# A change to a kernel

A Trainium2 kernel in raw Bass. Each change is traced through the code before it is run; then its result is given, and at the end why.

## The inputs

From the reference program:

~~~python
kernel_name = 'mk_flamingo_gated_d4_seqx_r4_b9c0dd'
~~~

The reference program's inputs, by name, type and shape:

~~~text
x: float32 [4, 1024, 256]
ctx_768: float32 [4, 77, 192]
mask_BxS2_bk0: bool [4, 77]
g_xattn: float32 [4]
g_ffn: float32 [4]
L0_xattn_ln_x_g: float32 [192]
L0_xattn_ln_x_b: float32 [192]
L0_xattn_ln_l_g: float32 [256]
L0_xattn_ln_l_b: float32 [256]
L0_xattn_qn_g: float32 [64]
L0_xattn_kn_g: float32 [64]
L0_xattn_Wq: float32 [256, 256]
L0_xattn_Wkv: float32 [512, 192]
L0_xattn_Wlkv: float32 [512, 256]
L0_xattn_Wo: float32 [256, 256]
L0_xattn_bo: float32 [256]
L0_ffn_router_w: float32 [256, 8]
L0_ffn_router_b: float32 [8]
L0_ffn_expert_w: float32 [8, 256, 256]
L0_ffn_expert_b: float32 [8, 256]
L1_xattn_Wq: float32 [256, 256]
L1_xattn_bq: float32 [256]
L1_xattn_Wk: float32 [192, 256]
L1_xattn_bk: float32 [256]
L1_xattn_Wv: float32 [192, 256]
L1_xattn_bv: float32 [256]
L1_xattn_Wo: float32 [256, 256]
L1_xattn_bo: float32 [256]
L1_ffn_gate_w: float32 [256, 8]
L1_ffn_w1: float32 [8, 256, 128]
L1_ffn_w2: float32 [8, 128, 256]
L1_ffn_w3: float32 [8, 256, 128]
L2_xattn_Wq: float32 [256, 1024]
L2_xattn_Wkv: float32 [192, 2048]
L2_xattn_Wproj: float32 [1024, 256]
L2_xattn_bproj: float32 [256]
L2_ffn_kernel: float32 [256, 256]
L2_ffn_bias: float32 [256]
L2_ffn_a: float32 [256, 16]
L2_ffn_b: float32 [16, 256]
L3_xattn_Wq: float32 [256, 256]
L3_xattn_bq: float32 [256]
L3_xattn_Wk: float32 [192, 256]
L3_xattn_bk: float32 [256]
L3_xattn_Wv: float32 [192, 256]
L3_xattn_bv: float32 [256]
L3_xattn_W1: float32 [256, 512]
L3_xattn_b1: float32 [512]
L3_xattn_W2: float32 [512, 256]
L3_xattn_b2: float32 [256]
L3_ffn_router_w: float32 [8, 256]
L3_ffn_w1: float32 [8, 256, 1024]
L3_ffn_b1: float32 [8, 1024]
L3_ffn_w2: float32 [8, 1024, 256]
L3_ffn_b2: float32 [8, 256]
~~~

## The kernel

This version passes the check below. Parts that the changes do not touch are left out, as marked.

~~~python
from contextlib import ExitStack, contextmanager
import concourse.bass as bass
from concourse import mybir
F32 = mybir.dt.float32
BF16 = mybir.dt.bfloat16
U8 = mybir.dt.uint8
U32 = mybir.dt.uint32
ALU = mybir.AluOpType
ACT = mybir.ActivationFunctionType
AX = mybir.AxisListType
P = 128
B, S, D = 4, 1024, 256
T = S // P
DK = D // P
BLK = 512
NB = S // BLK
TB = BLK // P
M = 77
# ... lines 19 to 21 left out
H0, DH0 = 4, 64
H1, DH1 = 16, 16
H2, DH2 = 16, 64
G = DK
HG = H1 // G
# ... lines 27 to 44 left out
def flamingo_kernel(nc, a, out, upto=8):
    ctx = ExitStack()
    with ctx:
        named = []
        def sb(name, shape, dt=F32, stack=ctx):
            named.append(name)
            name = name if stack is ctx else f"{name}_{len(named)}"
            return stack.enter_context(nc.sbuf_tensor(name, shape, dt))
# ... lines 53 to 55 left out
        def bank(i, n=512):
            return psum[:, 512 * i:512 * i + n]
# ... lines 58 to 64 left out
        def stage(name, count):
# ... lines 66 to 70 left out
                def _(sp):
                    sp.sem_clear(range(old[0].num, old[-1].num + 1))
# ... lines 73 to 76 left out
        ident = sb("ident", [P, P])
# ... lines 78 to 82 left out
        tg = sb("tg", [P, 8])
        neg_half = sb("neg_half", [P, 16])
        rank = sb("rank", [P, T, E])
# ... lines 86 to 92 stand in the diff
        prob = sb("prob", [P, B * T])
        taken = sb("taken", [P, E])
        x = sb("x", [P, T, D])
        xn = sb("xn", [P, T, D])
        xT = sb("xT", [P, DK, S])
# ... lines 98 to 107 left out
        w0_o = wsb("w0_o", [P, DK, D])
# ... lines 109 to 118 left out
        w2_q = wsb("w2_q", [P, DK, H2 * DH2])
        w2_kv = wsb("w2_kv", [P, 2, 2 * H2 * DH2])
        w2_o = wsb("w2_o", [P, H2 * DH2 // P, D])
# ... lines 122 to 138 left out
        def loaded(eng, group):
            eng.wait_ge(*loads[group])
# ... lines 141 to 145 left out
        with stage("prepare", 9) as (block, (zeroed, selected, tanhed, maxed, absmax, scaled,
# ... lines 147 to 179 left out
            def _(pool):
# ... lines 181 to 198 left out
                def choose(ap, op, value, base, pattern, mult):
                    pool.affine_select(out=ap, in_=ap, compare_op=op, fill=value, base=base, pattern=pattern,
                                       channel_multiplier=mult).then_inc(selected, 1)
                choose(ident[:, :], ALU.not_equal, 1.0, 0, [[-1, P]], 1)
                choose(upper[:, :], ALU.is_ge, 0.0, 0, [[1, P]], -1)
                choose(head_of_feature[:, :], ALU.is_ge, 0.0, 0, [[-DH1, HG]], 1)
# ... lines 205 to 211 stand in the diff
                pool.wait_ge(maxed, 1)
                pool.partition_all_reduce(kscale[:, 1:2], kscale[:, 0:1], P,
                                          bass.bass_isa.ReduceOp.max).then_inc(absmax, 1)
            @block.scalar
            def _(act):
                loaded(act, "cols")
                act.activation(tg[:, :], cols[:, COLS["gates"]:COLS["gates"] + 8], ACT.Tanh).then_inc(tanhed, 1)
            @block.vector
            def _(dve):
                dve.memset(zeros[:, :, :], 0.0).then_inc(cleared, 1)
# ... lines 222 to 244 left out
        def tiles_of(c):
            return range(c * TB, (c + 1) * TB)
        def tok(t):
            return slice(t * P, (t + 1) * P)
        def blk(c):
            return slice(c * BLK, (c + 1) * BLK)
# ... lines 251 to 285 left out
                def _(pe):
                    for c in range(NB):
                        for t in tiles_of(c):
                            pe.wait_ge(normed, T * (rounds - 1) + t + 1)
                            for k in range(DK):
                                pe.transpose(bank(DK * c + k)[:, tok(t % TB)], xn[:, t, tok(k)],
                                             ident[:, :]).then_inc(turned, 1)
# ... lines 293 to 302 left out
        def project_stage(name, o_tok, w, group, chunks, gate, c0=0, count=T):
            with stage(name, 4) as (block, (turned, evac, summed, updated)), ExitStack() as tmp:
                oT = sb("oT", [P, 2, chunks, P], stack=tmp)
# ... lines 306 to 327 left out
                def _(act):
                    for t in range(count):
                        act.wait_ge(turned, chunks * (t + 1))
                        if t >= 2:
                            act.wait_ge(summed, t - 1)
                        for i in range(per):
                            n = min(4, chunks - 4 * i)
                            act.activation(oT[:, t % 2, 4 * i:4 * i + n, :],
                                           bank(per * (t % 2) + i, n * P).rearrange("p (k q) -> p k q", q=P),
                                           ACT.Copy).then_inc(evac, 1)
                @block.vector
                def _(dve):
                    for t in range(count):
# ... lines 341 to 346 stand in the diff
                c_tok = sb("c_tok", [M, C], stack=tmp)
                c_nrm = sb("c_nrm", [M, C], stack=tmp)
# ... lines 349 to 384 left out
                def _(pool):
                    pool.wait_ge(stated, 2)
                    pool.tensor_scalar(rs[:, 0:1], mv[:, 1:2], EPS, None, ALU.add).then_inc(added, 1)
                    pool.wait_ge(added, 1)
                    pool.tensor_tensor(rs[:, 1:2], rs[:, 0:1], neg_half[0:M, 0:1], ALU.pow).then_inc(powed, 1)
                @block.tensor
                def _(pe):
                    pe.wait_ge(cs, 16)
                    pe.transpose(bank(0, M), c_tok[:, 0:P], ident[0:M, 0:M])
                    pe.transpose(bank(1, M)[0:C1, :], c_tok[:, P:C], ident[0:M, 0:M]).then_inc(turned, 1)
                    pe.wait_ge(normed, 1)
                    pe.transpose(bank(2, M), c_nrm[:, 0:P], ident[0:M, 0:M])
                    pe.transpose(bank(3, M)[0:C1, :], c_nrm[:, P:C], ident[0:M, 0:M]).then_inc(turned, 1)
                @block.scalar
                def _(act):
                    act.wait_ge(turned, 1)
                    act.activation(ctxT[:, 0, :], bank(0, M), ACT.Copy).then_inc(evac, 1)
                    act.activation(ctxT[0:C1, 1, :], bank(1, M)[0:C1, :], ACT.Copy).then_inc(evac, 1)
                    act.wait_ge(turned, 2)
                    act.activation(cnT[:, 0, :], bank(2, M), ACT.Identity, bias=col("ln_x_b", 0),
                                   scale=col("ln_x_g", 0)).then_inc(evac, 1)
                    act.activation(cnT[0:C1, 1, :], bank(3, M)[0:C1, :], ACT.Identity,
                                   bias=col("ln_x_b", 1)[0:C1, :], scale=col("ln_x_g", 1)[0:C1, :]).then_inc(evac, 1)
        NK0 = T + 1
        KEYS0 = S + M
        def key_rows(j):
            return P if j < T else M
# ... lines 412 to 422 stand in the diff
                @block.tensor
                def _(pe):
                    loaded(pe, "w0")
                    def turn_tile(j):
# ... lines 427 to 434 left out
                        mm.then_inc(turned, 1)
# ... lines 436 to 464 left out
                def _(act):
                    def evacuate(j):
# ... lines 467 to 469 left out
                        if j < T:
                            act.activation(qT[:, :, tok(j)], both[:, 0:DK, :], ACT.Identity,
                                           scale=col("qn_g"), bias=0.0)
                        for i in range(2):
                            r = slice(DH0 * i, DH0 * (i + 1))
                            op = act.activation(kT[r, i::2, j * P:j * P + n], both[r, DK:2 * DK, :], ACT.Identity,
                                                scale=col("kn_g")[r, :], bias=0.0)
                        op.then_inc(evac, 1)
                    for j in range(NK0):
                        n = key_rows(j)
                        lo = 0 if j < T else D
                        act.wait_ge(qk_done, j + 1)
                        if j >= 2:
# ... lines 483 to 490 stand in the diff
                    evacuate(NK0 - 2)
                    evacuate(NK0 - 1)
                @block.vector
                def _(dve):
                    def scale_tile(j):
# ... lines 496 to 498 left out
                        if j >= 2:
                            dve.wait_ge(turned, j - 1)
                        dve.tensor_tensor(qk[0:n, j % 2, h * DH0:].rearrange("p (h d) -> p h d", d=DH0),
                                          qk_bank(j)[0:n, h * DH0:].rearrange("p (h d) -> p h d", d=DH0),
                                          ri[0:n, j, h:].unsqueeze(2).to_broadcast([n, 2 * H0 - h, DH0]),
                                          ALU.mult).then_inc(normed, 1)
                    def bf_tile(j):
                        n = key_rows(j)
                        dve.wait_ge(evac, j + 1)
                        if j < T:
                            dve.tensor_copy(qTb[:, :, tok(j)], qT[:, :, tok(j)])
# ... lines 510 to 516 stand in the diff
                        dve.wait_ge(squared, j + 1)
                        dve.tensor_reduce(ss[0:n, j, h:], sq[0:n, j % 2, h * DH0:].rearrange("p (h d) -> p h d", d=DH0),
                                          AX.X, ALU.add).then_inc(summed, 1)
# ... lines 520 to 527 left out
                def _(pool):
                    for i in range(2):
                        pool.memset(kT[DH0 * (1 - i):DH0 * (2 - i), i::2, :], 0.0).then_inc(cleared, 1)
                    pool.wait_ge(cleared, 2)
                    for j in range(NK0):
                        n = key_rows(j)
                        h = 0 if j < T else H0
                        pool.wait_ge(summed, j + 1)
                        pool.tensor_scalar(fl[0:n, j, h:], ss[0:n, j, h:], 1.0 / DH0, 1e-16, ALU.mult,
                                           ALU.max).then_inc(floored, 1)
# ... lines 538 to 551 stand in the diff
                    return divmod(u, NB)
                def ring(u, j):
                    return bank(3 + (u * R + j + 1) % 3)
                @block.tensor
                def _(pe):
                    def score_max(u, q):
# ... lines 558 to 560 left out
                        if u * TB + q:
                            pe.wait_ge(maxed, u * TB + q)
# ... lines 563 to 578 left out
                    def turn_max(u):
                        pe.wait_ge(maxed, TB * (u + 1))
                        bank_free(u, -1)
                        for q in range(TB):
                            mm = pe.transpose(ring(u, -1)[0:1, tok(q)], mx[:, u % 2, q:q + 1], ident[:, :])
                        mm.then_inc(turned, 1)
                    def scores(u, j):
                        h, c = unit(u)
                        w = key_rows(j)
                        if j == 0:
                            pe.wait_ge(shifted, u + 1)
# ... lines 590 to 592 left out
                        pe.matmul(ring(u, j)[0:w, :], ones_bf[0:1, 0:w], shift[:, u % 2, :],
                                  start=False, stop=True).then_inc(sdone, 1)
                    def values(u, j):
                        h = unit(u)[0]
                        n = u * NK0 + j
                        w = key_rows(j)
# ... lines 599 to 609 stand in the diff
                    for n in range(UNITS * NK0 + 2):
                        u, j = divmod(n, NK0)
                        if u < UNITS:
                            scores(u, j)
# ... lines 614 to 620 left out
                def _(act):
                    for n in range(UNITS * NK0):
                        u, j = divmod(n, NK0)
                        w = key_rows(j)
# ... lines 625 to 631 stand in the diff
                def _(dve):
                    def find_shift(u):
                        for q in range(TB):
                            dve.wait_ge(scored, u * TB + q + 1)
                            dve.tensor_reduce(mx[:, u % 2, q:q + 1], psum[:, 0:KEYS0], AX.X,
                                              ALU.max).then_inc(maxed, 1)
                        dve.wait_ge(turned, u + 1)
                        dve.tensor_scalar(shift[:, u % 2, :], ring(u, -1)[0:1, :], -1.0, None,
                                          ALU.mult).then_inc(shifted, 1)
# ... lines 641 to 651 stand in the diff
                        if u + 1 < UNITS:
                            find_shift(u + 1)
                        outputs(u)
# ... lines 655 to 672 left out
        def moe0_stage():
            with stage("moe0", 10) as (block, (logged, centred, exped, step, weighted, turned, wt_ready,
# ... lines 675 to 722 left out
                def _(dve):
                    chain = chained(dve, step)
                    total, inverse, best, order, gate = (s1[:, i, :] for i in range(5))
# ... lines 726 to 847 left out
                    def update(t):
                        dve.wait_ge(down, PAIRS * (t + 1))
                        dve.scalar_tensor_tensor(out=x[:, t, :], in0=bank(5 + t % 2, D), scalar=tg[:, 5:6],
                                                 in1=x[:, t, :], op0=ALU.mult, op1=ALU.add).then_inc(updated, 1)
# ... lines 852 to 894 left out
                def _(act):
                    for i in range(G * NB):
                        g, c = divmod(i, NB)
                        act.wait_ge(q_done, i + 1)
                        act.activation(qT[:, g, blk(c)], bank(i % 2), ACT.Identity,
                                       bias=col(bq, g)).then_inc(q_evac, 1)
# ... lines 901 to 922 left out
                def _(pool):
                    for g in range(G):
                        pool.tensor_copy(vbig[:, :, g, DH1::DH1 + 1], head_of_row[:, :, :])
                    for i in range(G * NB):
                        g, c = divmod(i, NB)
                        pool.wait_ge(q_evac, i + 1)
                        pool.tensor_copy(qTb[:, g, blk(c)], qT[:, g, blk(c)])
        def small_shift_stage(name, qTb, kbdb, shift, clip):
            with stage(name, 5) as (block, (scored, maxed, capped, turned, shifted)), ExitStack() as tmp:
                mx = sb("mx", [P, T, H1], stack=tmp)
# ... lines 933 to 966 left out
                def _(act):
                    for c in range(NB):
                        act.wait_ge(turned, c + 1)
                        act.activation(shift[:, blk(c)], bank(6 + c)[0:H1, :], ACT.Copy,
                                       scale=-1.0).then_inc(shifted, 1)
# ... lines 972 to 974 left out
                pt = sb("pt", [P, NPT, BLK], stack=tmp)
                rc = sb("rc", [P, 2, TB, HG], stack=tmp)
# ... lines 977 to 1036 left out
        def clipped_attend_stage(name, qT, kbd, vbig, shift, o_tok):
            with stage(name, 7) as (block, (sdone, clipped, shifted, edone, pv, recd, ok)), ExitStack() as tmp:
                NPT = 4
                sc = sb("sc", [P, NPT, BLK], stack=tmp)
                pt = sb("pt", [P, NPT, BLK], stack=tmp)
                rc = sb("rc", [P, 2, TB, HG], stack=tmp)
# ... lines 1043 to 1049 left out
                def _(pe):
                    def scores(n):
# ... lines 1052 to 1059 left out
                    def values(n):
# ... lines 1061 to 1066 left out
                        for q in range(TB):
                            mm = pe.matmul(bank(4 + 2 * (u % 2) + q // 2)[:, VW * (q % 2):VW * (q % 2 + 1)],
                                           pt[0:w, n % NPT, tok(q)], vbig[0:w, ch, g, :],
                                           start=(ch == 0 and q % 2 == 0), stop=(ch == len(CH) - 1),
                                           skip_group_check=True)
# ... lines 1072 to 1078 left out
                def _(act):
                    for n in range(NB * N):
# ... lines 1081 to 1085 left out
                        act.activation(pt[0:w, n % NPT, :], sc[0:w, n % NPT, :], ACT.Exp,
                                       scale=float(DH1) ** -0.5).then_inc(edone, 1)
                @block.vector
                def _(dve):
# ... lines 1090 to 1104 left out
                    def subtract(n):
                        w = CH[where(n)[2]][1]
                        dve.wait_ge(clipped, n + 1)
                        dve.tensor_tensor(sc[0:w, n % NPT, :], sc[0:w, n % NPT, :], bank(2 + n % 2)[0:w, :],
                                          ALU.add).then_inc(shifted, 1)
                    for n in range(total):
                        w = CH[where(n)[2]][1]
                        dve.wait_ge(sdone, n + 1)
                        if n >= NPT:
                            dve.wait_ge(edone, n - NPT + 1)
# ... lines 1115 to 1118 left out
                        if n >= len(CH) + 3 and (n - 3) % len(CH) == 0:
                            normalise((n - 3) // len(CH) - 1)
                    subtract(total - 1)
# ... lines 1122 to 1128 stand in the diff
                    for j in range(KC2):
                        for kc, r in enumerate((P, C1)):
                            mm = pe.matmul(bank(j // 4)[:, (j % 4) * M:(j % 4 + 1) * M], w2_kv[0:r, kc, tok(j)],
                                           ctxT[0:r, kc, :], start=(kc == 0), stop=(kc == 1))
                    mm.then_inc(k_done, 1)
                    for i in range(2):
                        for kc, r in enumerate((P, C1)):
                            mm = pe.matmul(bank(2 + i)[0:M, :], ctxT[0:r, kc, :],
                                           w2_kv[0:r, kc, H2 * DH2 + 512 * i:H2 * DH2 + 512 * (i + 1)],
                                           start=(kc == 0), stop=(kc == 1))
                        mm.then_inc(v_done, 1)
                @block.scalar
# ... lines 1141 to 1251 stand in the diff
                @block.tensor
                def _(pe):
                    loaded(pe, "lora")
# ... lines 1255 to 1259 left out
                    for t in range(T):
                        if t >= 4:
                            pe.wait_ge(updated, t - 3)
# ... lines 1263 to 1268 left out
                def _(act):
                    for c in range(NB):
                        act.wait_ge(a_done, c + 1)
                        act.activation(lowT[:, c, :], bank(c)[0:16, :], ACT.Copy).then_inc(a_evac, 1)
                @block.vector
                def _(dve):
                    for t in range(T):
                        dve.wait_ge(summed, t + 1)
                        dve.scalar_tensor_tensor(out=x[:, t, :], in0=bank(2 + t % 4, D), scalar=tg[:, 6:7],
                                                 in1=x[:, t, :], op0=ALU.mult, op1=ALU.add).then_inc(updated, 1)
        def mlp3_stage(o_tok):
            with stage("mlp3", 6) as (block, (turned, evac, h_done, h_evac, summed, updated)), ExitStack() as tmp:
                oT = sb("oT", [P, DK, S], stack=tmp)
# ... lines 1282 to 1324 left out
                def _(dve):
                    for t in range(T):
                        dve.wait_ge(summed, t + 1)
                        dve.scalar_tensor_tensor(out=x[:, t, :], in0=bank(6 + t % 2, D), scalar=tg[:, 3:4],
                                                 in1=x[:, t, :], op0=ALU.mult, op1=ALU.add).then_inc(updated, 1)
# ... lines 1330 to 1335 left out
                before = sb("before", [P, T + 1, E], stack=tmp)
                cum = sb("cum", [P, T, E], stack=tmp)
                s1 = sb("s1", [P, 8, T], stack=tmp)
                to = sb("to", [P, T], U32, stack=tmp)
                @block.sync
                def _(sp):
                    sp.dma_start(residual.rearrange("(b t p) d -> b p t d", p=P, t=T)[bass.ds(b, 1)]
                                 .rearrange("o p t d -> p (o t) d"), x[:, :, :]).then_inc(saved, 16)
                    sp.wait_ge(saved, 16)
# ... lines 1345 to 1357 left out
                def _(act):
                    act.wait_ge(centred, 1)
                    act.activation(ex[:, :, :], lg[:, :, :], ACT.Exp).then_inc(exped, 1)
# ... lines 1361 to 1398 left out
                def _(pool):
                    pool.wait_ge(placed, 1)
                    for t in range(T):
                        pool.indirect_dma_start(out=slots_in, out_offset=bass.IndirectOffsetOnAxis(
                            ap=to[:, t:t + 1], axis=0), in_=xn[:, t, :], in_offset=None,
                            bounds_check=SLOTS - 1, oob_is_err=False).then_inc(sent, 16)
                    pool.wait_ge(sent, b * (16 * T) + 16 * T)
# ... lines 1406 to 1453 left out
                def _(act):
                    for n in range(2 * FC):
                        half, f = divmod(n, FC)
                        act.wait_ge(up_done, n + 1)
                        act.activation(hT[:, f, half * HALF:(half + 1) * HALF], bank(4 + n % 2, HALF), ACT.Gelu,
                                       bias=b1[:, f:f + 1]).then_inc(gelued, 1)
# ... lines 1460 to 1468 left out
        def expert_loads(sp, e, buf, loading):
            w1, w2, b1, b2, tk = buf
# ... lines 1471 to 1503 left out
                def _(pool):
                    pool.wait_ge(indexed, 1)
                    for t in range(T):
                        pool.indirect_dma_start(out=got[:, t, :], out_offset=None, in_=slots_out,
                                                in_offset=bass.IndirectOffsetOnAxis(ap=idx[:, t:t + 1], axis=0),
                                                bounds_check=SLOTS - 1, oob_is_err=True).then_inc(fetched[t], 16)
# ... lines 1510 to 1513 left out
        with nc.Fori(0, B) as b:
# ... lines 1515 to 1517 left out
            with ExitStack() as tmp:
                qT = sb("qT0", [P, DK, S], stack=tmp)
# ... lines 1520 to 1529 stand in the diff
            if upto > 2:
                norm_stage("norm2", bias_row="bo1")
                with ExitStack() as tmp:
# ... lines 1533 to 1538 left out
                norm_stage("norm3")
                moe1_stage()
# ... lines 1541 to 1557 stand in the diff
            if upto > 6:
                norm_stage("norm6", bias_row="b2_3")
                with ExitStack() as tmp:
# ... lines 1561 to 1571 left out
                    def _(sp):
                        sp.dma_start(out.rearrange("(b t p) d -> b p t d", p=P, t=T)[bass.ds(b, 1)]
                                     .rearrange("o p t d -> p (o t) d"), x[:, :, :]).then_inc(dumped, 16)
                        sp.wait_ge(dumped, 16)
                        for group in loads:
                            loaded(sp, group)
# ... lines 1578 to 1588 left out
                    def _(sp):
                        expert_loads(sp, 0, bufs[0], loading)
                        sp.wait_ge(loading, 16 * 5)
# ... lines 1592 to 1641 left out
~~~

## The check

Each version is built for the chip and then run in the instruction-level simulator with its race detector on. The run must end, and the outputs must be finite and agree with the reference within bounds. A version can fail by a data race, a semaphore race, a deadlock, NaN or inf, wrong values, a read of memory that it has not written, or a refusal by the build. The simulator fills memory that was never written with NaN and refuses most reads of bytes that still belong to an earlier tile. The race detector takes semaphore waits and drains, with what follows from them, as order. Queue order serves between TensorE's matmuls and transposes, except in the row-tile case below; on another engine it does not order a compute instruction's write after an earlier compute instruction's read, whatever the distance. It also counts as data races, when nothing orders them, two engines on one PSUM bank and 32-partition quadrant, reads included; two matmuls from different row tiles of one tiling mode into one bank and quadrant; and two Pool instructions in which different Q7 cores both read or both write the same 16 partitions, the cores being counted from each operand's start partition. A wait on an engine's compute instruction covers its earlier compute instructions. Most reads of SBUF or PSUM bytes last written under another tensor's name are refused, padding included.

## Change 1, to the kernel above

~~~diff
--- before.py
+++ after.py
@@ -86,7 +86,7 @@
         head_of_feature = sb("head_of_feature", [P, HG])
         head_of_row = sb("head_of_row", [P, len(CH), HG])
         pick_row = sb("pick_row", [H1, G, GM], BF16)
-        pick2 = sb("pick2", [H2, H2, M], BF16)
+        pick2 = sb("pick2", [2, 2, M], BF16)
         mask_col = sb("mask_col", [M, 1])
         mask_row = sb("mask_row", [1, M], BF16)
         slot = sb("slot", [P, B * T], U32)
@@ -205,7 +205,7 @@
                 choose(head_of_row[:, :, :], ALU.is_ge, 0.0, 0, [[P, len(CH)], [-M, HG]], 1)
                 choose(pick_row[:, :, :].rearrange("p g (h m) -> p g h m", m=M), ALU.not_equal, 1.0, 0,
                        [[-HG, G], [-1, HG], [0, M]], 1)
-                choose(pick2[:, :, :], ALU.not_equal, 1.0, 0, [[-1, H2], [0, M]], 1)
+                choose(pick2[:, :, :], ALU.not_equal, 1.0, 0, [[-1, 2], [0, M]], 1)
                 pool.wait_ge(selected, 6)
                 choose(head_of_feature[:, :], ALU.is_ge, 0.0, DH1 - 1, [[DH1, HG]], -1)
                 choose(head_of_row[:, :, :], ALU.is_ge, 0.0, M - 1, [[-P, len(CH)], [M, HG]], -1)
@@ -341,6 +341,29 @@
                         dve.wait_ge(summed, t + 1)
                         dve.scalar_tensor_tensor(out=x[:, c0 + t, :], in0=bank(6 + t % 2, D), scalar=tg[:, gate:gate + 1],
                                                  in1=x[:, c0 + t, :], op0=ALU.mult, op1=ALU.add).then_inc(updated, 1)
+        def project_T_stage(name, oT, w, group, chunks, gate):
+            with stage(name, 2) as (block, (summed, updated)):
+                @block.tensor
+                def _(pe):
+                    loaded(pe, group)
+                    for t in range(T):
+                        if t >= 4:
+                            pe.wait_ge(updated, t - 3)
+                        for k in range(chunks):
+                            mm = pe.matmul(bank(t % 4, D), oT[:, k, tok(t)], w[:, k, :],
+                                           start=(k == 0), stop=(k == chunks - 1))
+                        mm.then_inc(summed, 1)
+                @block.vector
+                def _(dve):
+                    for t in range(T):
+                        dve.wait_ge(summed, t + 1)
+                        dve.scalar_tensor_tensor(out=x[:, t, :], in0=bank(t % 4, D), scalar=tg[:, gate:gate + 1],
+                                                 in1=x[:, t, :], op0=ALU.mult, op1=ALU.add).then_inc(updated, 1)
+        def halves(h):
+            return (slice(64 * (h % 2), 64 * (h % 2) + 64), slice(64 - 64 * (h % 2), 128 - 64 * (h % 2)))
+        NPT = 4
+        def probs(n):
+            return xn[:, 2 * (n % NPT):2 * (n % NPT) + 2, :].rearrange("p t d -> p (t d)")
         def load_stage(b):
             with stage("load", 11) as (block, (xs, cs, ms, stated, added, powed, normed, masked, turned,
                                                evac, rep)), ExitStack() as tmp:
@@ -412,11 +435,12 @@
         def qkv0_stage(qT, kT, qTb, kTb, v_aug):
             with stage("qkv0", 11) as (block, (qk_done, v_done, squared, summed, floored, powed, normed, turned,
                                                evac, v_evac, cleared)), ExitStack() as tmp:
-                sq = sb("sq", [P, 2, 2 * D], stack=tmp)
+                sq = xn[:, 0:4, :].rearrange("p (i z) d -> p i (z d)", i=2)
+                qk = xn[:, 4:8, :].rearrange("p (i z) d -> p i (z d)", i=2)
                 ss = sb("ss", [P, NK0, 2 * H0], stack=tmp)
                 fl = sb("fl", [P, NK0, 2 * H0], stack=tmp)
                 ri = sb("ri", [P, NK0, 2 * H0], stack=tmp)
-                qk = sb("qk", [P, 2, 2 * D], stack=tmp)
+                v_pairs = v_aug[:, :, :, :].rearrange("p j (k i) (z d) -> p (j k) (i z) d", i=2, z=2)
                 QB = 3
                 def qk_bank(j):
                     return bank((0, 1, 6)[j % QB])
@@ -483,8 +507,8 @@
                             act.wait_ge(summed, j - 1)
                         act.activation(sq[0:n, j % 2, lo:], qk_bank(j)[0:n, lo:], ACT.Square).then_inc(squared, 1)
                         act.wait_ge(v_done, j + 1)
-                        act.activation(v_aug[0:n, j, :, 0:DH0],
-                                       bank(2 + j % 2, D)[0:n, :].rearrange("p (h d) -> p h d", d=DH0),
+                        act.activation(v_pairs[0:n, j * DK:(j + 1) * DK, 0::3, :],
+                                       bank(2 + j % 2, D)[0:n, :].rearrange("p (k i d) -> p k i d", i=2, d=DH0),
                                        ACT.Copy).then_inc(v_evac, 1)
                         if j >= 2:
                             evacuate(j - 2)
@@ -510,7 +534,7 @@
                         for i in range(2):
                             r = slice(DH0 * i, DH0 * (i + 1))
                             dve.tensor_copy(kTb[r, :, j * P:j * P + n], kT[r, i::2, j * P:j * P + n])
-                    dve.memset(v_aug[:, :, :, DH0:DH0 + 1], 1.0)
+                    dve.memset(v_pairs[:, :, 1:3, :], 1.0)
                     for j in range(NK0):
                         n = key_rows(j)
                         h = 0 if j < T else H0
@@ -538,14 +562,12 @@
                         pool.wait_ge(floored, j + 1)
                         pool.tensor_tensor(ri[0:n, j, h:], fl[0:n, j, h:], neg_half[0:n, h:2 * H0],
                                            ALU.pow).then_inc(powed, 1)
-        def attend0_stage(qT, kT, qTb, kTb, v_aug, o_tok):
+        def attend0_stage(qT, kT, qTb, kTb, v_aug, oT):
             with stage("attend0", 9) as (block, (scored, maxed, turned, shifted, sdone, edone, pv, ok,
                                                  recd)), ExitStack() as tmp:
                 mx = sb("mx", [P, 2, TB], stack=tmp)
                 shift = sb("shift", [1, 2, BLK], BF16, stack=tmp)
-                NPT = 4
-                pt = sb("pt", [P, NPT, BLK], stack=tmp)
-                rc = sb("rc", [P, 2, TB], stack=tmp)
+                rc = sb("rc", [P, BLK], stack=tmp)
                 UNITS = H0 * NB
                 R = NK0 + 1
                 def unit(u):
@@ -599,11 +621,8 @@
                         pe.wait_ge(edone, n + 1)
                         if j == 0 and u >= 2:
                             pe.wait_ge(ok, u - 1)
-                        for q in range(TB):
-                            mm = pe.matmul(bank(6 + u % 2)[:, q * (DH0 + 1):(q + 1) * (DH0 + 1)],
-                                           pt[0:w, n % NPT, tok(q)], v_aug[0:w, j, h, :],
-                                           start=(j == 0 and q == 0), stop=(j == NK0 - 1), skip_group_check=True)
-                        mm.then_inc(pv, 1)
+                        pe.matmul(bank(6 + u % 2), v_aug[0:w, j, h, :], probs(n)[0:w, :],
+                                  start=(j == 0), stop=(j == NK0 - 1)).then_inc(pv, 1)
                     for q in range(TB):
                         score_max(0, q)
                     turn_max(0)
@@ -625,7 +644,7 @@
                         act.wait_ge(sdone, n + 1)
                         if n >= NPT:
                             act.wait_ge(pv, n - NPT + 1)
-                        act.activation(pt[0:w, n % NPT, :], ring(u, j)[0:w, :], ACT.Exp,
+                        act.activation(probs(n)[0:w, :], ring(u, j)[0:w, :], ACT.Exp,
                                        scale=float(DH0) ** -0.5,
                                        bias=(mask_col[:, 0:1] if j == T else 0.0)).then_inc(edone, 1)
                 @block.vector
@@ -641,11 +660,12 @@
                     def outputs(u):
                         h, c = unit(u)
                         dve.wait_ge(pv, NK0 * (u + 1))
-                        o = bank(6 + u % 2, TB * (DH0 + 1)).rearrange("p (q d) -> p q d", d=DH0 + 1)
-                        dve.reciprocal(rc[:, u % 2, :].unsqueeze(2), o[:, :, DH0:DH0 + 1]).then_inc(recd, 1)
+                        mine, sums = halves(h)
+                        if u:
+                            dve.wait_ge(ok, u)
+                        dve.reciprocal(rc[mine, :], bank(6 + u % 2)[sums, :]).then_inc(recd, 1)
                         dve.wait_ge(recd, u + 1)
-                        dve.tensor_tensor(o_tok[:, c * TB:(c + 1) * TB, h * DH0:(h + 1) * DH0], o[:, :, 0:DH0],
-                                          rc[:, u % 2, :].unsqueeze(2).to_broadcast([P, TB, DH0]),
+                        dve.tensor_tensor(oT[mine, h // 2, blk(c)], bank(6 + u % 2)[mine, :], rc[mine, :],
                                           ALU.mult).then_inc(ok, 1)
                     find_shift(0)
                     for u in range(UNITS):
@@ -1122,7 +1142,8 @@
                     normalise(NB * G - 1)
         KC2 = H2 * DH2 // P
         def kv2_stage(kT, kTb, v_aug):
-            with stage("kv2", 4) as (block, (k_done, k_evac, v_done, v_evac)):
+            with stage("kv2", 5) as (block, (k_done, k_evac, v_done, v_evac, cleared)):
+                v_pairs = v_aug[:, :, :].rearrange("p (k i) (z d) -> p k (i z) d", i=2, z=2)
                 @block.tensor
                 def _(pe):
                     loaded(pe, "w2")
@@ -1141,111 +1162,187 @@
                 def _(act):
                     act.wait_ge(k_done, 1)
                     for i in range(2):
-                        act.activation(kT[:, 4 * i:4 * i + 4, :], bank(i, 4 * M).rearrange("p (j m) -> p j m", m=M),
-                                       ACT.Copy).then_inc(k_evac, 1)
-                @block.vector
-                def _(dve):
-                    dve.memset(v_aug[:, :, DH2:DH2 + 1], 1.0)
+                        for p in range(2):
+                            r = slice(DH2 * p, DH2 * (p + 1))
+                            act.activation(kT[r, 8 * i + p:8 * i + 8:2, :],
+                                           bank(i, 4 * M)[r, :].rearrange("p (j m) -> p j m", m=M),
+                                           ACT.Copy).then_inc(k_evac, 1)
+                @block.vector
+                def _(dve):
                     for i in range(2):
                         dve.wait_ge(v_done, i + 1)
-                        dve.tensor_copy(v_aug[:, 8 * i:8 * i + 8, 0:DH2],
-                                        bank(2 + i)[0:M, :].rearrange("p (h d) -> p h d", d=DH2)).then_inc(v_evac, 1)
+                        dve.tensor_copy(v_pairs[0:M, 4 * i:4 * i + 4, 0::3, :],
+                                        bank(2 + i)[0:M, :].rearrange("p (k i d) -> p k i d", i=2, d=DH2)
+                                        ).then_inc(v_evac, 1)
                 @block.gpsimd
                 def _(pool):
-                    pool.wait_ge(k_evac, 2)
-                    pool.tensor_copy(kTb[:, :, :], kT[:, :, :])
-        def attend2_stage(c, qT, qTb, kT, kTb, v_aug, o_tok):
-            with stage("attend2", 12) as (block, (q_done, q_evac, q_bf, scored, maxed, turned, shifted, sdone,
-                                                  edone, pv, recd, ok)), ExitStack() as tmp:
-                mx = sb("mx", [P, TB, H2], stack=tmp)
-                shift = sb("shift", [H2, BLK], BF16, stack=tmp)
-                NPT = 2
-                pt = sb("pt", [M, NPT, BLK], stack=tmp)
-                rc = sb("rc", [P, 2, TB], stack=tmp)
-                HB = 4
-                def head(h):
-                    return slice(DH2 * (h % 2), DH2 * (h % 2) + DH2), h // 2
-                def heads_of(i):
-                    return range(2 * HB * (i % 2) + i // 2, 2 * HB * (i % 2) + i // 2 + 2 * HB, 2)
+                    for p in range(2):
+                        pool.memset(kT[DH2 * (1 - p):DH2 * (2 - p), p::2, :], 0.0).then_inc(cleared, 1)
+                    pool.wait_ge(cleared, 2)
+                    pool.memset(v_pairs[:, :, 1:3, :], 1.0).then_inc(cleared, 1)
+                    pool.memset(xn[:, :, :], 0.0).then_inc(cleared, 1)
+                    pool.wait_ge(cleared, 4)
+                    pool.wait_ge(k_evac, 4)
+                    for p in range(2):
+                        r = slice(DH2 * p, DH2 * (p + 1))
+                        pool.tensor_copy(kTb[r, :, :], kT[r, p::2, :]).then_inc(cleared, 1)
+                    pool.wait_ge(cleared, 6)
+        def attend2_stage(kT, kTb, v_aug):
+            with stage("attend2", 14) as (block, (q_done, q_evac, q_bf, scored, maxed, turned, shifted, sdone,
+                                                  edone, pv, recd, ok, summed,
+                                                  updated)), ExitStack() as tmp:
+                qT = sb("qT2", [P, 3, BLK], stack=tmp)
+                qTb = sb("qTb2", [P, 3, BLK], BF16, stack=tmp)
+                oT = sb("oT2", [P, KC2, BLK], stack=tmp)
+                mx = sb("mx", [P, TB, 2], stack=tmp)
+                shift = sb("shift", [2, BLK], BF16, stack=tmp)
+                rc = sb("rc", [P, BLK], stack=tmp)
+                UNITS = NB * KC2
                 @block.tensor
                 def _(pe):
-                    for j in range(KC2):
-                        if j >= 2:
-                            pe.wait_ge(q_evac, j - 1)
-                        for k in range(DK):
-                            mm = pe.matmul(bank(4 + j % 2), w2_q[:, k, tok(j)], xT[:, k, blk(c)],
-                                           start=(k == 0), stop=(k == DK - 1))
+                    def queries(u):
+                        c, k = divmod(u, KC2)
+                        if u:
+                            pe.wait_ge(q_evac, u)
+                        for kc in range(DK):
+                            mm = pe.matmul(bank(0), w2_q[:, kc, tok(k)], xT[:, kc, blk(c)],
+                                           start=(kc == 0), stop=(kc == DK - 1))
                         mm.then_inc(q_done, 1)
-                    pe.wait_ge(q_bf, KC2)
-                    for t in range(TB):
-                        for i in range(H2 // HB):
-                            n = t * (H2 // HB) + i
-                            if n >= 4:
-                                pe.wait_ge(maxed, n - 3)
-                            for s, h in enumerate(heads_of(i)):
-                                r, k = head(h)
-                                mm = pe.matmul(bank(i)[:, s * M:(s + 1) * M], qTb[r, k, tok(t)],
+                    def score_max(u):
+                        k = u % KC2
+                        pe.wait_ge(q_bf, u + 1)
+                        for i in range(2):
+                            r = halves(i)[0]
+                            if u:
+                                pe.wait_ge(maxed, 2 * (u - 1) + i + 1)
+                            for t in range(TB):
+                                mm = pe.matmul(bank(1 + i)[:, t * M:(t + 1) * M], qTb[r, u % 3, tok(t)],
                                                kTb[r, k, :], start=True, stop=True, skip_group_check=True)
                             mm.then_inc(scored, 1)
-                    pe.wait_ge(maxed, TB * (H2 // HB))
-                    for t in range(TB):
-                        mm = pe.transpose(bank(0)[0:H2, tok(t)], mx[:, t, :], ident[:, :])
-                    mm.then_inc(turned, 1)
-                    pe.wait_ge(shifted, 1)
-                    pe.wait_ge(q_evac, KC2)
-                    def scores(h):
-                        r, k = head(h)
-                        if h >= 2:
-                            pe.wait_ge(edone, h - 1)
-                        pe.matmul(bank(6 + h % 2)[0:M, :], kT[r, k, :], qT[r, k, :], start=True, stop=False)
-                        pe.matmul(bank(6 + h % 2)[0:M, :], pick2[:, h, :], shift[:, :], start=False,
+                    def turn_max(u):
+                        pe.wait_ge(maxed, 2 * (u + 1))
+                        if u:
+                            pe.wait_ge(shifted, u)
+                        for t in range(TB):
+                            mm = pe.transpose(bank(3)[0:2, tok(t)], mx[:, t, :], ident[:, :])
+                        mm.then_inc(turned, 1)
+                    def scores(u, i):
+                        k = u % KC2
+                        n = 2 * u + i
+                        if i == 0:
+                            pe.wait_ge(shifted, u + 1)
+                        if n >= 2:
+                            pe.wait_ge(edone, n - 1)
+                        pe.matmul(bank(4 + i)[0:M, :], kT[:, 2 * k + i, :], qT[:, u % 3, :], start=True, stop=False)
+                        pe.matmul(bank(4 + i)[0:M, :], pick2[:, i, :], shift[:, :], start=False,
                                   stop=True).then_inc(sdone, 1)
-                    def values(h):
-                        pe.wait_ge(edone, h + 1)
-                        if h >= 2:
-                            pe.wait_ge(ok, h - 1)
-                        for q in range(TB):
-                            mm = pe.matmul(bank(4 + h % 2)[:, q * (DH2 + 1):(q + 1) * (DH2 + 1)],
-                                           pt[:, h % NPT, tok(q)], v_aug[:, h, :], start=True, stop=True)
-                        mm.then_inc(pv, 1)
-                    for h in range(H2 + 1):
-                        if h < H2:
-                            scores(h)
-                        if h:
-                            values(h - 1)
+                    def values(u, i):
+                        n = 2 * u + i
+                        pe.wait_ge(edone, n + 1)
+                        if n >= 2:
+                            pe.wait_ge(ok, n - 1)
+                        if u >= KC2 and u % KC2 == 0:
+                            pe.wait_ge(updated, TB * (u // KC2))
+                        pe.matmul(bank(6 + i), v_aug[:, 2 * (u % KC2) + i, :], probs(n), start=True,
+                                  stop=True).then_inc(pv, 1)
+                    def project(c):
+                        pe.wait_ge(ok, 2 * KC2 * (c + 1))
+                        for t in tiles_of(c):
+                            if t % TB >= 2:
+                                pe.wait_ge(updated, t - 1)
+                            for k in range(KC2):
+                                mm = pe.matmul(bank(6 + t % 2, D), oT[:, k, tok(t % TB)], w2_o[:, k, :],
+                                               start=(k == 0), stop=(k == KC2 - 1))
+                            mm.then_inc(summed, 1)
+                    loaded(pe, "w2")
+                    queries(0)
+                    queries(1)
+                    score_max(0)
+                    turn_max(0)
+                    for u in range(UNITS):
+                        scores(u, 0)
+                        if u + 1 < UNITS:
+                            score_max(u + 1)
+                        scores(u, 1)
+                        if u and u % KC2 == 0:
+                            project(u // KC2 - 1)
+                        values(u, 0)
+                        if u + 2 < UNITS:
+                            queries(u + 2)
+                        if u + 1 < UNITS:
+                            turn_max(u + 1)
+                        values(u, 1)
+                    project(NB - 1)
                 @block.scalar
                 def _(act):
-                    for j in range(KC2):
-                        act.wait_ge(q_done, j + 1)
-                        act.activation(qT[:, j, :], bank(4 + j % 2), ACT.Copy).then_inc(q_evac, 1)
-                    for h in range(H2):
-                        act.wait_ge(sdone, h + 1)
-                        if h >= NPT:
-                            act.wait_ge(pv, h - NPT + 1)
-                        act.activation(pt[:, h % NPT, :], bank(6 + h % 2)[0:M, :], ACT.Exp,
-                                       scale=float(DH2) ** -0.5).then_inc(edone, 1)
-                @block.vector
-                def _(dve):
-                    for j in range(KC2):
-                        dve.wait_ge(q_evac, j + 1)
-                        dve.tensor_copy(qTb[:, j, :], qT[:, j, :]).then_inc(q_bf, 1)
-                    for t in range(TB):
-                        for i in range(H2 // HB):
-                            dve.wait_ge(scored, t * (H2 // HB) + i + 1)
-                            hs = heads_of(i)
-                            dve.tensor_reduce(mx[:, t, hs[0]:hs[-1] + 1:2],
-                                              bank(i, HB * M).rearrange("p (h m) -> p h m", m=M),
+                    def queries(u):
+                        act.wait_ge(q_done, u + 1)
+                        if u >= 3:
+                            act.wait_ge(sdone, 2 * (u - 2))
+                            act.wait_ge(q_bf, u - 2)
+                        act.activation(qT[:, u % 3, :], bank(0), ACT.Copy).then_inc(q_evac, 1)
+                    def shift_rows(u):
+                        act.wait_ge(turned, u + 1)
+                        if u:
+                            act.wait_ge(sdone, 2 * u)
+                        act.activation(shift[:, :], bank(3)[0:2, :], ACT.Copy, scale=-1.0).then_inc(shifted, 1)
+                    queries(0)
+                    queries(1)
+                    shift_rows(0)
+                    for u in range(UNITS):
+                        for i in range(2):
+                            n = 2 * u + i
+                            act.wait_ge(sdone, n + 1)
+                            if n >= NPT:
+                                act.wait_ge(pv, n - NPT + 1)
+                            act.activation(probs(n)[0:M, :], bank(4 + i)[0:M, :], ACT.Exp,
+                                           scale=float(DH2) ** -0.5).then_inc(edone, 1)
+                        if u + 2 < UNITS:
+                            queries(u + 2)
+                        if u + 1 < UNITS:
+                            shift_rows(u + 1)
+                @block.gpsimd
+                def _(pool):
+                    for u in range(UNITS):
+                        pool.wait_ge(q_evac, u + 1)
+                        if u >= 3:
+                            pool.wait_ge(scored, 2 * (u - 2))
+                        pool.tensor_copy(qTb[:, u % 3, :], qT[:, u % 3, :]).then_inc(q_bf, 1)
+                @block.vector
+                def _(dve):
+                    def largest(u):
+                        for i in range(2):
+                            dve.wait_ge(scored, 2 * u + i + 1)
+                            if u:
+                                dve.wait_ge(turned, u)
+                            dve.tensor_reduce(mx[:, :, i], bank(1 + i, TB * M).rearrange("p (t m) -> p t m", m=M),
                                               AX.X, ALU.max).then_inc(maxed, 1)
-                    dve.wait_ge(turned, 1)
-                    dve.tensor_scalar(shift[:, :], bank(0)[0:H2, :], -1.0, None, ALU.mult).then_inc(shifted, 1)
-                    for h in range(H2):
-                        dve.wait_ge(pv, h + 1)
-                        o = bank(4 + h % 2, TB * (DH2 + 1)).rearrange("p (q d) -> p q d", d=DH2 + 1)
-                        dve.reciprocal(rc[:, h % 2, :].unsqueeze(2), o[:, :, DH2:]).then_inc(recd, 1)
-                        dve.wait_ge(recd, h + 1)
-                        dve.tensor_tensor(o_tok[:, :, h * DH2:(h + 1) * DH2], o[:, :, 0:DH2],
-                                          rc[:, h % 2, :].unsqueeze(2).to_broadcast([P, TB, DH2]),
+                    def outputs(u, i):
+                        n = 2 * u + i
+                        mine, sums = halves(i)
+                        dve.wait_ge(pv, n + 1)
+                        if i == 0 and u >= KC2 and u % KC2 == 0:
+                            dve.wait_ge(summed, TB * (u // KC2))
+                        if n >= 2:
+                            dve.wait_ge(ok, n - 1)
+                        dve.reciprocal(rc[mine, :], bank(6 + i)[sums, :]).then_inc(recd, 1)
+                        dve.wait_ge(recd, n + 1)
+                        dve.tensor_tensor(oT[mine, u % KC2, :], bank(6 + i)[mine, :], rc[mine, :],
                                           ALU.mult).then_inc(ok, 1)
+                    def update(c):
+                        for t in tiles_of(c):
+                            dve.wait_ge(summed, t + 1)
+                            dve.scalar_tensor_tensor(out=x[:, t, :], in0=bank(6 + t % 2, D), scalar=tg[:, 2:3],
+                                                     in1=x[:, t, :], op0=ALU.mult, op1=ALU.add).then_inc(updated, 1)
+                    largest(0)
+                    for u in range(UNITS):
+                        if u + 1 < UNITS:
+                            largest(u + 1)
+                        if u and u % KC2 == 0:
+                            update(u // KC2 - 1)
+                        outputs(u, 0)
+                        outputs(u, 1)
+                    update(NB - 1)
         def lora_stage():
             with stage("lora", 4) as (block, (a_done, a_evac, summed, updated)), ExitStack() as tmp:
                 lowT = sb("lowT", [16, NB, BLK], stack=tmp)
@@ -1520,10 +1617,10 @@
                 kT = sb("kT0", [P, H0, KEYS0 + 3], stack=tmp)
                 qTb = sb("qTb0", [P, DK, S], BF16, stack=tmp)
                 kTb = sb("kTb0", [P, DK, KEYS0 + 3], BF16, stack=tmp)
-                v_aug = sb("v0", [P, NK0, H0, DH0 + 1], stack=tmp)
+                v_aug = sb("v0", [P, NK0, H0, 2 * DH0], stack=tmp)
                 qkv0_stage(qT, kT, qTb, kTb, v_aug)
-                attend0_stage(qT, kT, qTb, kTb, v_aug, xn)
-            project_stage("project0", xn, w0_o, "w0", DK, 0)
+                attend0_stage(qT, kT, qTb, kTb, v_aug, xT)
+            project_T_stage("project0", xT, w0_o, "w0", DK, 0)
             if upto > 1:
                 norm_stage("norm1")
                 moe0_stage()
@@ -1541,17 +1638,11 @@
             if upto > 4:
                 norm_stage("norm4", bias_row="bproj")
                 with ExitStack() as tmp:
-                    kT = sb("kT2", [P, KC2, M], stack=tmp)
+                    kT = sb("kT2", [P, H2, M], stack=tmp)
                     kTb = sb("kTb2", [P, KC2, M], BF16, stack=tmp)
-                    v_aug = sb("v2", [M, H2, DH2 + 1], stack=tmp)
-                    qT = sb("qT2", [P, KC2, BLK], stack=tmp)
-                    o_tok = sb("o2", [P, TB, H2 * DH2], stack=tmp)
+                    v_aug = sb("v2", [P, H2, 2 * DH2], stack=tmp)
                     kv2_stage(kT, kTb, v_aug)
-                    for c in range(NB):
-                        with ExitStack() as tmp2:
-                            qTb = sb("qTb2", [P, KC2, BLK], BF16, stack=tmp2)
-                            attend2_stage(c, qT, qTb, kT, kTb, v_aug, o_tok)
-                        project_stage("project2", o_tok, w2_o, "w2", KC2, 2, c * TB, TB)
+                    attend2_stage(kT, kTb, v_aug)
             if upto > 5:
                 norm_stage("norm5", bias_row="bias2")
                 lora_stage()
~~~

### Trace

1. Hunks in order.
- `pick2` shrinks to [2, 2, M] bf16; its `choose` pattern becomes `[[-1, 2], [0, M]]`.
- New `project_T_stage` (banks 0-3, `summed`, `updated`), `halves`, and `probs(n)` aliased on `xn`.
- qkv0: `sq` and `qk` become views of `xn`; `v_pairs` is written at `0::3` by ACT and memset at `1:3` by DVE.
- attend0: `probs` replaces `pt`; one values matmul into banks 6/7; `rc` is [P, 512]; output goes to `xT`.
- kv2: `kT` becomes [P, 16, M] with Pool zero-fill, Pool memsets of `v_pairs` and `xn`, new `cleared`.
- attend2: rewritten, banks 0-7, 14 semaphores, 16 units.
- Callers: new shapes for v0, kT2, v2.

2. Layout of `v_pairs`. The index (i z) runs 0..3. Slots 0 and 3 are head even columns 0:64 and head odd columns 64:128; slots 1 and 2 hold ones. For an even head, output partitions 0:64 are values and 64:128 are sums; `halves(0)` gives mine 0:64, sums 64:128. For an odd head both are reversed, which `halves(1)` matches. `oT[mine, h // 2]` puts feature 64h+d at chunk h//2, partition 64(h%2)+d, the row order of `w0_o`. In qkv0 "(j k)" has 9×2 entries, and `j*DK:(j+1)*DK` selects k = 0, 1. The ACT write and the DVE memset touch disjoint bytes.

3. qkv0 aliases. `sq` is tiles 0:4 of `xn` as [P, 2, 512] and `qk` tiles 4:8, disjoint and of the old shapes, all under the name `xn`. Whether the qkv matmuls read `xn` lies in left-out lines 427-464.

4. attend0 `probs`. Slot n%4 is `xn` tiles 2s:2s+2, 512 columns. ACT waits `pv >= n-3` before overwriting; `pv` counts one per n as before. DVE reuses the single `rc`: for u=1 `wait_ge(ok, 1)` covers the multiply of u=0 before the reciprocal. PE reuses bank 6+u%2 after `ok >= u-1`. The reciprocal reads 64 PSUM partitions from 64 and writes SBUF from 0, one input only. The multiply has one PSUM input and one SBUF input, both starting at `mine`. Does `xT` have readers inside attend0? The printed scores lines use `qT`-family tensors; no printed line reads `xT`.

5. `project_T_stage`. t=4 reuses bank 0 after `updated >= 1`; t=7 reuses bank 3 after `updated >= 4`. DVE waits `summed >= t+1`. Ordered both ways.

6. kv2. ACT writes `kT[r, 8i+p::2]` on partitions 64p.., Pool zeroes partitions 64(1-p).. of heads p::2: disjoint bytes. `k_evac` reaches 4, as awaited. Pool neighbours: the two memsets write partitions 64:128 and 0:64, both counted from each operand's start but on different actual partitions, so no 16-partition group is written twice. `wait_ge(cleared, 2)` separates them from the 128-partition memsets, whose cores coincide. After `cleared >= 4` the two copies read and write partitions 0:64 and 64:128, again different groups. Count: 2+2+2 = 6, met.

7. Who writes `v2`? It is now `[P, H2, 2 * DH2]`, a fresh allocation. DVE writes `v_pairs[0:M, ..., 0::3, :]`, partitions 0:77. Pool writes `v_pairs[:, :, 1:3, :]`, all 128 partitions, slots 1 and 2 only. Partitions 77:128 of slots 0 and 3 have no writer in kv2, and both blocks that touch `v_aug` there are printed in full.

8. Who reads it? `pe.matmul(bank(6 + i), v_aug[:, 2 * (u % KC2) + i, :], probs(n), ...)` takes all 128 partitions and all 128 columns. For u=0, i=0 the stationary operand is head 0, columns 0:64 of which are slot 0; rows 77:128 there were never written under `v2`. Does `pool.memset(xn[:, :, :], 0.0)` close this? It zeroes rows 77:128 of the moving operand `probs`, so finite garbage would cancel arithmetically, but it writes nothing in `v_aug`. The stack allocation reuses bytes of earlier scoped tensors (qT0, kT0, v0, the stage-1 buffers), so the read hits bytes last written under another name or never written. attend0 slices `[0:w]` on both operands; attend2 does not. This read occurs on every schedule, at the first `values(0, 0)`.

9. What precedes `values(0, 0)` on PE: `queries(0)`, `queries(1)`, `score_max(0)`, `turn_max(0)`, `scores(0,0)`, `score_max(1)`, `scores(0,1)`.
- `queries(1)` waits `q_evac >= 1` before rewriting bank 0; ACT waits `q_done`.
- `score_max(0)`: rows 0:64 into bank 1, rows 64:128 into bank 2, so each row tile has its own bank; 4×77 = 308 columns fit.
- `score_max(1)` waits `maxed >= 1`, then 2; DVE `largest(1)` waits `turned >= 1` before rewriting `mx`.
- `turn_max(0)` waits `maxed >= 2`; `shift_rows(0)` waits `turned >= 1`; `scores(0,0)` waits `shifted >= 1`, an ACT increment that follows both `qT` copies.
- `kT[:, 2k+i, :]` is fully written by step 6. The `pick2` matmul (K=2) follows a full-array matmul, a different tiling mode.
No deadlock or race arises in this prefix.

10. Later trips, briefly. At u=8, `project(0)` waits `ok >= 16`; DVE in trip 7 runs `largest(8)` (needs `scored` 17, 18 from `score_max(8)`, issued in PE trip 7, and `turned >= 8`) then both outputs, so 16 is reached. DVE trip 8 runs `largest(9)`, needing `turned >= 9` from `turn_max(8)` in PE trip 7, then `update(0)`; `values(8,0)` waits `updated >= 4`. Banks 6/7 in `project` t=2 wait `updated >= 1`. `rc[mine]` reuse waits `ok >= n-1`. `shift` rewrite waits `sdone >= 2u`; `qT` slot u%3 waits `sdone >= 2(u-2)` and `q_bf >= u-2`. These close.

11. Space. attend0 scope: v0 grows from 9360 to 18432 bytes per partition, while `pt` (8192) goes and `rc` adds about 2048; in qkv0 `sq` and `qk` (8192) go. Stage 2: `kT` +2464, v2 +4032, `qT` 16384→6144, `qTb` 8192→3072, oT equal to o2. The total cannot be formed; growth is small. The count of 14 semaphores rests on the left-out body of `stage`.

12. Ranking. No fault appears before attend2 in the printed lines. The certain fault is the stationary read of `v2` rows 77:128 at `values(0, 0)`. The simulator should refuse it as a read of bytes not written under that name; if it passed as NaN fill, NaN times zero would spoil the output. The forecast is an unwritten-memory read.

Verdict before the run: it reads memory that it has not written, or goes out of bounds (chance of passing: 5 in 100).

### Result

The version read memory that it had not written, or went out of bounds.

~~~text
RuntimeError: Attempt to read data for sbuf tensor v2_104 (id: 118) accessed memory that's potentially conflicting with
  - gT_97 (line 52, 
~~~

## Trying a fix

Steps 7 and 8 found this: `v2_104` is their `v2`, and `gT_97` likely the earlier tensor at those bytes; the message is cut after "line 52, ". The `values` matmul must contract only written rows, so both operands need `0:M`; that needs no new write or ordering.

~~~diff
--- before.py
+++ after.py
@@ -1244,5 +1244,5 @@
                         if u >= KC2 and u % KC2 == 0:
                             pe.wait_ge(updated, TB * (u // KC2))
-                        pe.matmul(bank(6 + i), v_aug[:, 2 * (u % KC2) + i, :], probs(n), start=True,
+                        pe.matmul(bank(6 + i), v_aug[0:M, 2 * (u % KC2) + i, :], probs(n)[0:M, :], start=True,
                                   stop=True).then_inc(pv, 1)
                     def project(c):
~~~

Rows 0 to 76 of `v2` are written in all four slots, and `probs(n)[0:M, :]` by the activation, so the read is covered and the sums still contract every key. No count, wait or allocation changes, and `attend0` already contracts M rows this way for its last key tile. The `xn` memset becomes unneeded but harmless. The remaining risk is a second fault later in `attend2`, whose waits close when traced. Chance of passing: 90 in 100.

The patched version passed the check.

The run confirms that reading only rows 0 to 76 of `v2` closes the fault, and that no second fault lay behind it in the simulator; the patched version was not run on a chip. The patch cures the fault with no added order. It gives up the change's 128-row contraction in this matmul. Writing rows 77 to 127 of slots 0 and 3 in `kv2_stage`, before the read, would be another place to mend.

## Why change 1 failed

The check's own rule decides the case: most reads of bytes last written under another tensor's name are refused, padding included, and this matmul's read of `v2` is one of them. Before the change `v2` and `pt` were allocated with M = 77 partitions, so `v_aug[:, h, :]` could name no unwritten row.

On a chip (not run), finite stale bytes would cancel against the zeros of `xn` and NaN or inf patterns likely would not; the contents of `gT` are not printed, so harm stays unsettled.

The trace in hindsight. Steps 7 and 8 decided it. One remark in step 4 is false: the printed lines of attend0's `scores` name `ones_bf` and `shift`, not `qT`-family tensors, and its other matmul lines are left out. Step 8 guessed the earlier owners ("qT0, kT0, v0, the stage-1 buffers"); the message names `gT_97`, whose allocation is not printed. Steps 3, 4 and 11 rested on left-out lines. The results settle them: the build accepted the space and the 14 semaphores, and the patched version leaves qkv0, attend0 and every wait of attend2 unchanged, so the orderings of steps 9 and 10 hold in the simulator. Step 12's doubt resolved as a refused read, not NaN.

To carry over. When a change pads a matmul's contraction from M rows to 128, check that the padded rows of both operands are written under their own tensor names before the read; zeroing one operand's padding does not cover the other's.
